# Fused four-layer graph network in raw Bass: GRU aggregation, hyperbolic layer, edge softmax and a five-round MLP, with hand-placed semaphores across five engines

A Trainium2 kernel in raw Bass, reviewed for correctness before it was run.

## The reference

~~~python
import numpy as np
import jax
import jax.numpy as jnp
def _softmax(x, axis=-1):
    return jax.nn.softmax(x, axis=axis)
def _gelu(x):
    return jax.nn.gelu(x, approximate=True)
def _silu(x):
    return jax.nn.silu(x)
def _sigmoid(x):
    return jax.nn.sigmoid(x)
def _layernorm(x, axis=-1, eps=1e-05):
    m = jnp.mean(x, axis=axis, keepdims=True)
    v = jnp.var(x, axis=axis, keepdims=True)
    return (x - m) / jnp.sqrt(v + eps)
def _scatter_add(tgt, idx, src, axis=0):
    return tgt.at[idx].add(src)
def _segment_sum(src, seg, n):
    return jax.ops.segment_sum(src, seg, n)
kernel_name = 'mk_adj_resnorm_d4_adj_r2_c7b944'
def setup_inputs(seed: int=0):
    np.random.seed(seed)
    _w = jnp.asarray
    def _rec_inputs():
        import jax
        import jax.numpy as jnp
        _gk = jax.random.key(seed)
        x = -0.0005207 + 1.001 * jax.random.normal(jax.random.fold_in(_gk, 1), (4096, 128), jnp.float32)
        _a = jax.random.bernoulli(jax.random.fold_in(_gk, 2), 0.000488281, (4096, 4096))
        _a = jnp.logical_or(_a, jnp.swapaxes(_a, -1, -2))
        _a = jnp.logical_or(_a, jnp.eye(4096, dtype=bool))
        _af = _a.astype(jnp.float32)
        _af = _af * jax.random.uniform(jax.random.fold_in(_gk, 3), (4096, 4096), jnp.float32, 0.05, 1)
        adj = _af
        return (x, adj)
    x, adj = _rec_inputs()
    def _L0_gnn_setup():
        import jax, jax.numpy as jnp
        import numpy as np
        N, DIM = (8192, 128)
        def _gru_cell(x, h, W_ih, W_hh, b_ih, b_hh):
            gi = x @ W_ih.T + b_ih
            gh = h @ W_hh.T + b_hh
            i_r, i_z, i_n = jnp.split(gi, 3, axis=-1)
            h_r, h_z, h_n = jnp.split(gh, 3, axis=-1)
            r = jax.nn.sigmoid(i_r + h_r)
            z = jax.nn.sigmoid(i_z + h_z)
            n = jnp.tanh(i_n + r * h_n)
            return (1.0 - z) * n + z * h
        key = jax.random.key(seed)
        ks = jax.random.split(key, 8)
        states = jax.random.normal(ks[0], (N, DIM), dtype=jnp.float32)
        adj = jax.random.uniform(ks[1], (N, N), dtype=jnp.float32)
        s = 1.0 / np.sqrt(DIM)
        W_msg = jax.random.uniform(ks[2], (DIM, DIM), minval=-s, maxval=s, dtype=jnp.float32)
        b_msg = jax.random.uniform(ks[3], (DIM,), minval=-s, maxval=s, dtype=jnp.float32)
        W_ih = jax.random.uniform(ks[4], (3 * DIM, DIM), minval=-s, maxval=s, dtype=jnp.float32)
        W_hh = jax.random.uniform(ks[5], (3 * DIM, DIM), minval=-s, maxval=s, dtype=jnp.float32)
        b_ih = jax.random.uniform(ks[6], (3 * DIM,), minval=-s, maxval=s, dtype=jnp.float32)
        b_hh = jax.random.uniform(ks[7], (3 * DIM,), minval=-s, maxval=s, dtype=jnp.float32)
        return {'states': states, 'adj': adj, 'W_msg': W_msg, 'b_msg': b_msg, 'W_ih': W_ih, 'W_hh': W_hh, 'b_ih': b_ih, 'b_hh': b_hh}
    _L0_gnn_all = _L0_gnn_setup()
    _L0_gnn_in = {k: v for k, v in _L0_gnn_all.items() if k in ('W_msg', 'b_msg', 'W_ih', 'W_hh', 'b_ih', 'b_hh')}
    del _L0_gnn_all
    def _L1_gnn_setup():
        import jax, jax.numpy as jnp
        import numpy as np
        EPS = 1e-07
        MAX_TANH = 1.0 - 1e-06
        def _norm(v):
            return jnp.maximum(jnp.linalg.norm(v, axis=-1, keepdims=True), EPS)
        def log_map_zero(y):
            n = _norm(y)
            return jnp.arctanh(jnp.clip(n, 0.0, MAX_TANH)) * y / n
        def exp_map_zero(v):
            n = _norm(v)
            return jnp.tanh(n) * v / n
        def h_add(x, y):
            xy = jnp.sum(x * y, axis=-1, keepdims=True)
            x2 = jnp.sum(x * x, axis=-1, keepdims=True)
            y2 = jnp.sum(y * y, axis=-1, keepdims=True)
            num = (1.0 + 2.0 * xy + y2) * x + (1.0 - x2) * y
            den = 1.0 + 2.0 * xy + x2 * y2
            return num / jnp.maximum(den, EPS)
        def h_mul(x, W):
            return exp_map_zero(log_map_zero(x) @ W)
        key = jax.random.key(seed)
        k1, k2, k3, k4 = jax.random.split(key, 4)
        N, F_IN, F_OUT = (4096, 128, 128)
        x = 0.05 * jax.random.normal(k1, (N, F_IN), dtype=jnp.float32)
        a = (jax.random.uniform(k2, (N, N)) < 0.01).astype(jnp.float32)
        adj = a / jnp.maximum(a.sum(axis=1, keepdims=True), 1.0)
        lim_e = np.sqrt(6.0 / (F_IN + F_IN)) * np.sqrt(2.0)
        lim_l = np.sqrt(6.0 / (2 * F_IN + F_OUT)) * np.sqrt(2.0)
        embed = jax.random.uniform(k3, (F_IN, F_IN), minval=-lim_e, maxval=lim_e, dtype=jnp.float32)
        layer = jax.random.uniform(k4, (2 * F_IN, F_OUT), minval=-lim_l, maxval=lim_l, dtype=jnp.float32)
        embed_bias = jnp.zeros((F_IN,), dtype=jnp.float32)
        layer_bias = jnp.zeros((F_OUT,), dtype=jnp.float32)
        return {'x': x, 'adj': adj, 'embed': embed, 'layer': layer, 'embed_bias': embed_bias, 'layer_bias': layer_bias}
    _L1_gnn_all = _L1_gnn_setup()
    _L1_gnn_in = {k: v for k, v in _L1_gnn_all.items() if k in ('embed', 'layer', 'embed_bias', 'layer_bias')}
    del _L1_gnn_all
    def _L2_gnn_setup():
        import jax, jax.numpy as jnp
        import numpy as np
        N = 4096
        D = 128
        DENSITY = 0.01
        NEG_INF = -1000000000.0
        key = jax.random.key(seed)
        k_emb, k_mask, k_vals, k_h = jax.random.split(key, 4)
        emb = jax.random.normal(k_emb, (N, D), dtype=jnp.float32)
        u = jax.random.uniform(k_mask, (N, N), dtype=jnp.float32)
        vals = jax.random.uniform(k_vals, (N, N), dtype=jnp.float32)
        adj = jnp.where(u < DENSITY, vals, 0.0)
        idx = jnp.arange(N)
        adj = adj.at[idx, idx].set(1.0)
        H_v = 0.1 * jax.random.normal(k_h, (D, 1), dtype=jnp.float32)
        return {'emb': emb, 'adj': adj, 'H_v': H_v}
    _L2_gnn_all = _L2_gnn_setup()
    _L2_gnn_in = {k: v for k, v in _L2_gnn_all.items() if k in ('H_v',)}
    del _L2_gnn_all
    def _L3_gnn_setup():
        import jax, jax.numpy as jnp
        import numpy as np
        NEG_SLOPE = 0.01
        N_U, N_V = (4096, 4096)
        U_F, V_F = (128, 128)
        HIDS = [128, 128]
        NUM_ROUNDS = 3
        def _glorot(key, fan_in, fan_out):
            lim = np.sqrt(6.0 / (fan_in + fan_out)).astype(np.float32)
            return jax.random.uniform(key, (fan_in, fan_out), jnp.float32, -lim, lim)
        def _mlp(x, W1, b1, W2, b2, W3, b3):
            a = jax.nn.leaky_relu
            x = a(x @ W1 + b1, NEG_SLOPE)
            x = a(x @ W2 + b2, NEG_SLOPE)
            return a(x @ W3 + b3, NEG_SLOPE)
        key = jax.random.key(seed)
        ks = jax.random.split(key, 12)
        inp = {'u_node_feats': jax.random.normal(ks[0], (N_U, U_F), jnp.float32), 'v_node_feats': jax.random.normal(ks[1], (N_V, V_F), jnp.float32), 'uv_adj_mat': jax.random.uniform(ks[2], (N_V, N_U), jnp.float32), 'vu_adj_mat': jax.random.uniform(ks[3], (N_U, N_V), jnp.float32)}
        dims_uv = [U_F] + HIDS + [V_F]
        dims_vu = [V_F] + HIDS + [U_F]
        k = 4
        for tag, dims in (('uv', dims_uv), ('vu', dims_vu)):
            for i in range(3):
                inp[f'{tag}_W{i + 1}'] = _glorot(ks[k], dims[i], dims[i + 1])
                k += 1
                inp[f'{tag}_b{i + 1}'] = jnp.zeros((dims[i + 1],), jnp.float32)
        return inp
    _L3_gnn_all = _L3_gnn_setup()
    _L3_gnn_in = {k: v for k, v in _L3_gnn_all.items() if k in ('v_node_feats', 'uv_W1', 'uv_b1', 'uv_W2', 'uv_b2', 'uv_W3', 'uv_b3', 'vu_W1', 'vu_b1', 'vu_W2', 'vu_b2', 'vu_W3', 'vu_b3')}
    del _L3_gnn_all
    return {'x': x, 'adj': adj, 'L0_gnn_W_msg': _L0_gnn_in['W_msg'], 'L0_gnn_b_msg': _L0_gnn_in['b_msg'], 'L0_gnn_W_ih': _L0_gnn_in['W_ih'], 'L0_gnn_W_hh': _L0_gnn_in['W_hh'], 'L0_gnn_b_ih': _L0_gnn_in['b_ih'], 'L0_gnn_b_hh': _L0_gnn_in['b_hh'], 'L1_gnn_embed': _L1_gnn_in['embed'], 'L1_gnn_layer': _L1_gnn_in['layer'], 'L1_gnn_embed_bias': _L1_gnn_in['embed_bias'], 'L1_gnn_layer_bias': _L1_gnn_in['layer_bias'], 'L2_gnn_H_v': _L2_gnn_in['H_v'], 'L3_gnn_v_node_feats': _L3_gnn_in['v_node_feats'], 'L3_gnn_uv_W1': _L3_gnn_in['uv_W1'], 'L3_gnn_uv_b1': _L3_gnn_in['uv_b1'], 'L3_gnn_uv_W2': _L3_gnn_in['uv_W2'], 'L3_gnn_uv_b2': _L3_gnn_in['uv_b2'], 'L3_gnn_uv_W3': _L3_gnn_in['uv_W3'], 'L3_gnn_uv_b3': _L3_gnn_in['uv_b3'], 'L3_gnn_vu_W1': _L3_gnn_in['vu_W1'], 'L3_gnn_vu_b1': _L3_gnn_in['vu_b1'], 'L3_gnn_vu_W2': _L3_gnn_in['vu_W2'], 'L3_gnn_vu_b2': _L3_gnn_in['vu_b2'], 'L3_gnn_vu_W3': _L3_gnn_in['vu_W3'], 'L3_gnn_vu_b3': _L3_gnn_in['vu_b3']}
def reference(x, adj, L0_gnn_W_msg, L0_gnn_b_msg, L0_gnn_W_ih, L0_gnn_W_hh, L0_gnn_b_ih, L0_gnn_b_hh, L1_gnn_embed, L1_gnn_layer, L1_gnn_embed_bias, L1_gnn_layer_bias, L2_gnn_H_v, L3_gnn_v_node_feats, L3_gnn_uv_W1, L3_gnn_uv_b1, L3_gnn_uv_W2, L3_gnn_uv_b2, L3_gnn_uv_W3, L3_gnn_uv_b3, L3_gnn_vu_W1, L3_gnn_vu_b1, L3_gnn_vu_W2, L3_gnn_vu_b2, L3_gnn_vu_W3, L3_gnn_vu_b3):
    import jax
    import jax.numpy as jnp
    def _L0_gnn_ref(states, adj, W_msg, b_msg, W_ih, W_hh, b_ih, b_hh):
        import jax, jax.numpy as jnp
        import numpy as np
        N, DIM = (8192, 128)
        def _gru_cell(x, h, W_ih, W_hh, b_ih, b_hh):
            gi = x @ W_ih.T + b_ih
            gh = h @ W_hh.T + b_hh
            i_r, i_z, i_n = jnp.split(gi, 3, axis=-1)
            h_r, h_z, h_n = jnp.split(gh, 3, axis=-1)
            r = jax.nn.sigmoid(i_r + h_r)
            z = jax.nn.sigmoid(i_z + h_z)
            n = jnp.tanh(i_n + r * h_n)
            return (1.0 - z) * n + z * h
        agg = adj @ states
        msg = jax.nn.relu(agg @ W_msg.T + b_msg)
        return _gru_cell(msg, states, W_ih, W_hh, b_ih, b_hh)
    def _L1_gnn_ref(x, adj, embed, layer, embed_bias, layer_bias):
        import jax, jax.numpy as jnp
        import numpy as np
        EPS = 1e-07
        MAX_TANH = 1.0 - 1e-06
        def _norm(v):
            return jnp.maximum(jnp.linalg.norm(v, axis=-1, keepdims=True), EPS)
        def log_map_zero(y):
            n = _norm(y)
            return jnp.arctanh(jnp.clip(n, 0.0, MAX_TANH)) * y / n
        def exp_map_zero(v):
            n = _norm(v)
            return jnp.tanh(n) * v / n
        def h_add(x, y):
            xy = jnp.sum(x * y, axis=-1, keepdims=True)
            x2 = jnp.sum(x * x, axis=-1, keepdims=True)
            y2 = jnp.sum(y * y, axis=-1, keepdims=True)
            num = (1.0 + 2.0 * xy + y2) * x + (1.0 - x2) * y
            den = 1.0 + 2.0 * xy + x2 * y2
            return num / jnp.maximum(den, EPS)
        def h_mul(x, W):
            return exp_map_zero(log_map_zero(x) @ W)
        h = h_mul(x, embed)
        h = h_add(h, embed_bias[None, :])
        neigh = exp_map_zero(adj @ log_map_zero(h))
        out = h_mul(jnp.concatenate((x, neigh), axis=1), layer)
        out = h_add(out, layer_bias[None, :])
        return out
    def _L2_gnn_ref(emb, adj, H_v):
        import jax, jax.numpy as jnp
        import numpy as np
        N = 4096
        D = 128
        DENSITY = 0.01
        NEG_INF = -1000000000.0
        s = (emb @ H_v)[:, 0]
        mask = adj != 0.0
        logits = jnp.where(mask, adj * s[None, :], NEG_INF)
        alpha = jax.nn.softmax(logits, axis=1)
        alpha = jnp.where(mask, alpha, 0.0)
        return alpha @ emb
    def _L3_gnn_ref(u_node_feats, v_node_feats, uv_adj_mat, vu_adj_mat, uv_W1, uv_b1, uv_W2, uv_b2, uv_W3, uv_b3, vu_W1, vu_b1, vu_W2, vu_b2, vu_W3, vu_b3):
        import jax, jax.numpy as jnp
        import numpy as np
        NEG_SLOPE = 0.01
        N_U, N_V = (4096, 4096)
        U_F, V_F = (128, 128)
        HIDS = [128, 128]
        NUM_ROUNDS = 3
        def _glorot(key, fan_in, fan_out):
            lim = np.sqrt(6.0 / (fan_in + fan_out)).astype(np.float32)
            return jax.random.uniform(key, (fan_in, fan_out), jnp.float32, -lim, lim)
        def _mlp(x, W1, b1, W2, b2, W3, b3):
            a = jax.nn.leaky_relu
            x = a(x @ W1 + b1, NEG_SLOPE)
            x = a(x @ W2 + b2, NEG_SLOPE)
            return a(x @ W3 + b3, NEG_SLOPE)
        u, v = (u_node_feats, v_node_feats)
        for _ in range(NUM_ROUNDS):
            v = _mlp(uv_adj_mat @ u, uv_W1, uv_b1, uv_W2, uv_b2, uv_W3, uv_b3)
            u = _mlp(vu_adj_mat @ v, vu_W1, vu_b1, vu_W2, vu_b2, vu_W3, vu_b3)
        return v
    x = _layernorm(x + _L0_gnn_ref(x, adj, L0_gnn_W_msg, L0_gnn_b_msg, L0_gnn_W_ih, L0_gnn_W_hh, L0_gnn_b_ih, L0_gnn_b_hh), axis=-1)
    x = _layernorm(x + _L1_gnn_ref(x, adj, L1_gnn_embed, L1_gnn_layer, L1_gnn_embed_bias, L1_gnn_layer_bias), axis=-1)
    x = _layernorm(x + _L2_gnn_ref(x, adj, L2_gnn_H_v), axis=-1)
    x = _layernorm(x + _L3_gnn_ref(x, L3_gnn_v_node_feats, adj, adj, L3_gnn_uv_W1, L3_gnn_uv_b1, L3_gnn_uv_W2, L3_gnn_uv_b2, L3_gnn_uv_W3, L3_gnn_uv_b3, L3_gnn_vu_W1, L3_gnn_vu_b1, L3_gnn_vu_W2, L3_gnn_vu_b2, L3_gnn_vu_W3, L3_gnn_vu_b3), axis=-1)
    return x
_drawn_inputs = setup_inputs
def setup_inputs(seed=0):
    import zlib
    import numpy as np
    out = dict(_drawn_inputs(seed))
    spreads = {'L1_gnn_embed_bias': (0.0, 0.8),
     'L1_gnn_layer_bias': (0.0, 0.8),
     'L3_gnn_uv_b1': (0.0, 0.1),
     'L3_gnn_uv_b2': (0.0, 0.1),
     'L3_gnn_uv_b3': (0.0, 0.1),
     'L3_gnn_vu_b1': (0.0, 0.1),
     'L3_gnn_vu_b2': (0.0, 0.1),
     'L3_gnn_vu_b3': (0.0, 0.1)}
    factors = {'L0_gnn_b_msg': 7.45, 'L0_gnn_b_hh': 4.601, 'L1_gnn_embed': 7.213}
    for name, (base, spread) in spreads.items():
        noise = np.random.default_rng([zlib.crc32(name.encode()), seed]).standard_normal(out[name].shape)
        drawn = base * np.exp(spread * noise) if base else spread * noise
        out[name] = jnp.asarray(drawn.astype(out[name].dtype))
    for name, factor in factors.items():
        out[name] = (out[name] * factor).astype(out[name].dtype)
    return out
~~~

## The kernel

A first version; none has passed the check yet.

The kernel runs all four residual graph layers in one program. It streams the transposed adjacency through an eight-chunk SBUF ring once per pass, for eight passes in all. TensorE aggregates one 512-node block into two alternating PSUM banks while the previous block's epilogue matmuls are slotted between its chunks. ScalarE evaluates gates, exponentials and small row functions, VectorE does the remaining arithmetic, and counted semaphores with loop-dependent thresholds order every hand-over.

~~~python
import concourse.bass as bass
from concourse import mybir
from contextlib import ExitStack
FP32 = mybir.dt.float32
ALU = mybir.AluOpType
ACT = mybir.ActivationFunctionType
AX = mybir.AxisListType
N, F = 4096, 128
P = 128
TILES = N // P
BW = 512
BLOCKS = N // BW
QT = BW // P
CHUNKS = TILES // QT
NEG = -1e9
EPS = 1e-7
MAX_TANH = 1.0 - 1e-6
LN_EPS = 1e-5
SLOPE = 0.01
GRU, HYPER, ATTN, MLP0, ROUNDS = 0, 1, 2, 3, 5
GRU_STEPS, HYPER_STEPS, ATTN_STEPS, MLP_STEPS, LAST_STEPS = 67, 51, 33, 1, 6
PASSES = MLP0 + ROUNDS
SMALL = {GRU: 6, HYPER: 6, ATTN: 1}
(W_MSG, W_IH, W_HH, W_EMBED, W_TOP, W_BOT, W_UV, W_VU, W_ALL) = (0, 1, 4, 7, 8, 9, 10, 13, 16)
(C_MSG, C_IH, C_HH, C_UV, C_VU, C_ALL) = (0, 1, 4, 7, 9, 11)
R_EMBED, R_LAYER, R_HV, R_UV, R_VU, R_ALL = range(6)
class Steps:
    def __init__(self, engine, sem):
        self.engine, self.sem, self.base, self.n = engine, sem, 0, 0
    def then(self, instruction):
        self.n += 1
        instruction.then_inc(self.sem, 1)
        self.engine.wait_ge(self.sem, self.base + self.n)
    def loop(self, first, end, steps, body):
        start = self.base + self.n
        with self.engine.Fori(first, end) as b:
            self.base, self.n = (b - first) * steps + start, 0
            body(b)
            assert self.n == steps, self.n
        self.base, self.n = start + (end - first) * steps, 0
def small_before(layer, b):
    at = {GRU: 0, HYPER: SMALL[GRU] * BLOCKS, ATTN: (SMALL[GRU] + SMALL[HYPER]) * BLOCKS,
          PASSES - 1: (SMALL[GRU] + SMALL[HYPER] + SMALL[ATTN]) * BLOCKS}[layer]
    return b * SMALL.get(layer, 1) + at
def build(nc, adj, x_nodes, x_feats, weights, columns, rows, out):
    with ExitStack() as ctx:
        def sb(name, *shape):
            return ctx.enter_context(nc.sbuf_tensor(name, [P, *shape], FP32))
        def sem(name):
            return ctx.enter_context(nc.semaphore(name))
        ring = sb("ring", CHUNKS, QT, BW)
        nodes = [sb(f"nodes{i}", TILES, F) for i in range(4)]
        x_in, x_gru, lifted, top_part = nodes
        x_hyper, x_attn = x_gru, lifted
        rounds = [x_attn, x_in, x_gru, x_in, x_gru]
        written = [x_in, x_gru, x_in, x_gru, None]
        xT = sb("xT", N)
        w = sb("w", W_ALL, P)
        cols = sb("cols", C_ALL)
        bias_rz = sb("bias_rz", 2)
        brow = sb("brow", R_ALL, F)
        ident = sb("ident", P)
        ones = sb("ones", P)
        score = sb("score", TILES)
        x_sq = sb("x_sq", TILES)
        bias_sq = sb("bias_sq", 2)
        aggT = sb("aggT", BW)
        sqT = sb("sqT", BW)
        t = [sb(f"t{i}", BW) for i in range(6)]
        big = sb("big", QT, BW)
        valid = sb("valid", 2, BW)
        mx = sb("mx", QT, BW)
        stats = sb("stats", QT, 6)
        mv = sb("mv", QT, 2)
        s_in = sb("s_in", 2 * QT)
        s_out = sb("s_out", 2 * QT)
        sc = sb("sc", 24, QT)
        acc = ctx.enter_context(nc.psum_tensor("acc", [P, 2, BW], FP32))
        epi = ctx.enter_context(nc.psum_tensor("epi", [P, 6, BW], FP32))
        e = [epi[:, i, :] for i in range(6)]
        adj_loaded = [sem(f"adj_loaded{c}") for c in range(CHUNKS)]
        adj_used = sem("adj_used")
        params_loaded = sem("params_loaded")
        feats_loaded = sem("feats_loaded")
        consts_ready = sem("consts_ready")
        bias_ready = sem("bias_ready")
        agg_copied = sem("agg_copied")
        mm_done = sem("mm_done")
        act_part = sem("act_part")
        dve_part = sem("dve_part")
        gate_lin = sem("gate_lin")
        gate_new = sem("gate_new")
        gate_rz = sem("gate_rz")
        ln_out = sem("ln_out")
        w_copied = sem("w_copied")
        top_copied = sem("top_copied")
        small_asked, small_done = sem("small_asked"), sem("small_done")
        nodes_ready = sem("nodes_ready")
        hidden_lin = sem("hidden_lin")
        max_ready, max_turned = sem("max_ready"), sem("max_turned")
        maxcol_ready, maxrow_ready = sem("maxcol_ready"), sem("maxrow_ready")
        shifted = sem("shifted")
        probs_ready = sem("probs_ready")
        out_ready, out_stored = sem("out_ready"), sem("out_stored")
        dve_steps, pool_steps = sem("dve_steps"), sem("pool_steps")
        SLOTS = {GRU: 5, HYPER: 1, ATTN: 1}
        def mm_before(p, b):
            per = [SLOTS.get(k, 3) for k in range(PASSES)]
            return b * per[p] + sum(per[:p]) * BLOCKS
        block = ctx.enter_context(nc.Block())
        @block.sync
        def _(sp):
            sp.dma_start(w[:, :, :], weights).then_inc(params_loaded, 16)
            sp.dma_start(cols[:, :], columns).then_inc(params_loaded, 16)
            sp.dma_start(brow[:, :, :].rearrange("p r f -> p (r f)"),
                         rows.to_broadcast([P, R_ALL * F])).then_inc(params_loaded, 16)
            def load(g, b, c, first=False):
                if not first:
                    sp.wait_ge(adj_used, (g - 1) * CHUNKS + c + 1)
                sp.dma_start(ring[:, c, :, :], adj[b, c]).then_inc(adj_loaded[c], 16)
            sp.dma_start(x_in[:, 0:QT, :], x_nodes[:, 0:QT, :]).then_inc(feats_loaded, 16)
            for c in range(CHUNKS):
                load(0, 0, c, first=True)
                if c == 0:
                    sp.dma_start(x_in[:, QT:, :], x_nodes[:, QT:, :]).then_inc(feats_loaded, 16)
            sp.dma_start(xT[:, :], x_feats).then_inc(feats_loaded, 16)
            for p in range(PASSES):
                with sp.Fori(0 if p else 1, BLOCKS) as b:
                    for c in range(CHUNKS):
                        load(b + p * BLOCKS, b, c)
            sp.wait_ge(out_stored, 16 * BLOCKS)
        @block.gpsimd
        def _(pool):
            steps = Steps(pool, pool_steps)
            steps.then(nc.gpsimd.memset(ident[:, :], 0.0))
            nc.gpsimd.affine_select(out=ident[:, :], in_=ident[:, :], compare_op=ALU.not_equal,
                                    fill=1.0, base=0, pattern=[[-1, P]],
                                    channel_multiplier=1).then_inc(consts_ready, 1)
            nc.gpsimd.memset(ones[:, :], 1.0).then_inc(consts_ready, 1)
            def store(b):
                pool.wait_ge(out_ready, b + 1)
                nc.gpsimd.dma_start(out[:, bass.ds(b * QT, QT), :],
                                    top_part[:, bass.ds(b * QT, QT), :]).then_inc(out_stored, 16)
            with pool.Fori(0, BLOCKS) as b:
                store(b)
        @block.tensor
        def _(pe):
            def mm(o, lhsT, rhs, start=True, stop=True):
                return nc.tensor.matmul(o, lhsT, rhs, start=start, stop=stop)
            def weight(k):
                return w[:, k, :]
            def gru_msg(b):
                pe.wait_ge(agg_copied, b + 1)
                mm(e[0][:, :], weight(W_MSG), aggT[:, :]).then_inc(mm_done, 1)
            def gru_gates(b):
                pe.wait_ge(act_part, b * 2 + 1)
                feats = xT[:, bass.ds(b * BW, BW)]
                for g in range(2):
                    mm(e[1 + g][:, :], weight(W_IH + g), t[0][:, :], stop=False)
                    mm(e[1 + g][:, :], weight(W_HH + g), feats, start=False)
                mm(e[3][:, :], weight(W_IH + 2), t[0][:, :])
                mm(e[4][:, :], weight(W_HH + 2), feats).then_inc(mm_done, 1)
            def to_nodes(dst, src, done):
                for q in range(QT):
                    last = nc.tensor.transpose(dst[:, q * P:(q + 1) * P],
                                               src[:, q * P:(q + 1) * P], ident[:, :])
                last.then_inc(done, 1)
            def gru_turn(b):
                pe.wait_ge(dve_part, b + 1)
                to_nodes(e[5], t[3], mm_done)
            def gru_turn_back(b):
                pe.wait_ge(ln_out, b + 1)
                to_nodes(e[0], t[4], mm_done)
            def gru_embed(b):
                pe.wait_ge(act_part, b * 2 + 2)
                for k, o in ((W_EMBED, e[1]), (W_TOP, e[2])):
                    for q in range(QT):
                        s = slice(q * P, (q + 1) * P)
                        last = mm(o[:, s], t[5][:, s], weight(k))
                last.then_inc(mm_done, 1)
            def hyper_out(b):
                pe.wait_ge(agg_copied, b + (BLOCKS + 1))
                for q in range(QT):
                    s = slice(q * P, (q + 1) * P)
                    mm(e[0][:, s], aggT[:, s], weight(W_BOT))
                for q in range(QT):
                    last = mm(e[1][:, q:q + 1], sqT[:, q * P:(q + 1) * P], ones[:, 0:1])
                last.then_inc(mm_done, 1)
            def attn_turn(b):
                pe.wait_ge(dve_part, b + (BLOCKS + 1))
                to_nodes(e[4], t[0], mm_done)
            def mlp_slots(r):
                k = (W_UV, W_VU)[r % 2]
                n = r * BLOCKS
                def first(b):
                    pe.wait_ge(agg_copied, b + (MLP0 * BLOCKS + n + 1))
                    mm(e[0][:, :], weight(k), aggT[:, :]).then_inc(mm_done, 1)
                def second(b):
                    pe.wait_ge(dve_part, 2 * b + (2 * BLOCKS + 2 * n + 1))
                    mm(e[1][:, :], weight(k + 1), t[0][:, :]).then_inc(mm_done, 1)
                def third(b):
                    pe.wait_ge(dve_part, 2 * b + (2 * BLOCKS + 2 * n + 2))
                    for q in range(QT):
                        s = slice(q * P, (q + 1) * P)
                        last = mm(e[2][:, s], t[1][:, s], weight(k + 2))
                    last.then_inc(mm_done, 1)
                return {0: first, 2: second, 4: third}
            slots = [{0: gru_msg, 1: gru_gates, 3: gru_turn, 5: gru_turn_back, 6: gru_embed},
                     {0: hyper_out}, {1: attn_turn}]
            slots += [mlp_slots(r) for r in range(ROUNDS)]
            def run_slot(p, b, c):
                if c in slots[p]:
                    slots[p][c](b)
            def before_block(g, b):
                if not (isinstance(b, int) and g < 2):
                    pe.wait_ge(agg_copied, g - 1)
            def aggregate(p, value, b, bank, before, first=False):
                g = b + p * BLOCKS
                before_block(g, b)
                for c in range(CHUNKS):
                    if p and first:
                        pe.wait_ge(nodes_ready, (p - 1) * BLOCKS + c + 1)
                    pe.wait_ge(adj_loaded[c], g * 16 + 16)
                    for q in range(QT):
                        j = c * QT + q
                        last = mm(acc[:, bank, :], value[:, j, :], ring[:, c, q, :],
                                  start=j == 0, stop=j == TILES - 1)
                    last.then_inc(adj_used, 1)
                    if before:
                        run_slot(*before, c)
            def attend(b, bank, before):
                pe.wait_ge(max_ready, b + 1)
                to_nodes(e[2], mx[:, 0, :], max_turned)
                pe.wait_ge(maxcol_ready, b + 1)
                to_nodes(e[3], t[1], maxrow_ready)
                before_block(b + ATTN * BLOCKS, b)
                for c in range(CHUNKS):
                    pe.wait_ge(probs_ready, b * CHUNKS + (c + 1))
                    for q in range(QT):
                        j = c * QT + q
                        flags = dict(start=j == 0, stop=j == TILES - 1)
                        mm(acc[:, bank, :], x_hyper[:, j, :], ring[:, c, q, :], **flags)
                        last = mm(e[bank][:, :], ones[:, :], ring[:, c, q, :], **flags)
                    last.then_inc(adj_used, 1)
                    if before:
                        run_slot(*before, c)
            pe.wait_ge(params_loaded, 48)
            pe.wait_ge(consts_ready, 2)
            pe.wait_ge(feats_loaded, 48)
            for p in range(PASSES):
                value = [x_in, lifted, x_hyper, *rounds][p]
                def one(b, bank, before, first=False):
                    if p == ATTN:
                        attend(b, bank, before)
                    else:
                        aggregate(p, value, b, bank, before, first)
                if p == ATTN:
                    for c in range(CHUNKS):
                        run_slot(HYPER, BLOCKS - 1, c)
                    one(0, 0, None)
                else:
                    one(0, 0, (p - 1, BLOCKS - 1) if p else None, first=True)
                with pe.Fori(0, (BLOCKS - 2) // 2) as i:
                    for k in (1, 2):
                        one(i * 2 + k, k % 2, (p, i * 2 + (k - 1)))
                one(BLOCKS - 1, (BLOCKS - 1) % 2, (p, BLOCKS - 2))
            for c in range(CHUNKS):
                run_slot(PASSES - 1, BLOCKS - 1, c)
        @block.scalar
        def _(act):
            def aggregated(p, b):
                act.wait_ge(adj_used, (b + p * BLOCKS) * CHUNKS + CHUNKS)
            def small(layer, b, k, func):
                act.wait_ge(small_asked, small_before(layer, b) + k)
                nc.scalar.activation(s_out[:, :], s_in[:, :], func).then_inc(small_done, 1)
            def gru(b):
                aggregated(GRU, b)
                nc.scalar.activation(aggT[:, :], acc[:, b % 2, :], ACT.Copy).then_inc(agg_copied, 1)
                act.wait_ge(mm_done, mm_before(GRU, b) + 1)
                nc.scalar.activation(t[0][:, :], e[0][:, :], ACT.Relu,
                                     bias=cols[:, C_MSG:C_MSG + 1]).then_inc(act_part, 1)
                act.wait_ge(mm_done, mm_before(GRU, b) + 2)
                for g in range(2):
                    last = nc.scalar.activation(t[1 + g][:, :], e[1 + g][:, :], ACT.Sigmoid,
                                                bias=bias_rz[:, g:g + 1])
                last.then_inc(gate_rz, 1)
                act.wait_ge(gate_lin, b + 1)
                nc.scalar.activation(t[3][:, :], t[1][:, :], ACT.Tanh,
                                     bias=cols[:, C_IH + 2:C_IH + 3]).then_inc(gate_new, 1)
                small(GRU, b, 1, ACT.Sqrt)
                act.wait_ge(ln_out, b + 1)
                nc.scalar.activation(x_gru[:, bass.ds(b * QT, QT), :].rearrange("p q f -> p (q f)"),
                                     t[4][:, :], ACT.Copy)
                act.wait_ge(mm_done, mm_before(GRU, b) + 4)
                nc.scalar.activation(t[5][:, :], e[0][:, :], ACT.Copy).then_inc(act_part, 1)
                act.wait_ge(mm_done, mm_before(GRU, b) + 5)
                nc.scalar.activation(t[0][:, :], e[1][:, :], ACT.Copy).then_inc(w_copied, 1)
                nc.scalar.activation(top_part[:, bass.ds(b * QT, QT), :].rearrange("p q f -> p (q f)"),
                                     e[2][:, :], ACT.Copy).then_inc(top_copied, 1)
                for k, func in enumerate((ACT.Sqrt, ACT.Ln, ACT.Tanh, ACT.Sqrt, ACT.Ln)):
                    small(GRU, b, k + 2, func)
            def hyper(b):
                aggregated(HYPER, b)
                nc.scalar.activation(aggT[:, :], acc[:, b % 2, :], ACT.Copy)
                nc.scalar.activation(sqT[:, :], acc[:, b % 2, :], ACT.Square).then_inc(agg_copied, 1)
                for k, func in enumerate((ACT.Sqrt, ACT.Tanh, ACT.Sqrt, ACT.Ln, ACT.Tanh, ACT.Sqrt)):
                    small(HYPER, b, k + 1, func)
            def attn(b, before=None):
                for c in range(CHUNKS):
                    act.wait_ge(shifted, b * CHUNKS + (c + 1))
                    nc.scalar.activation(ring[:, c, :, :], ring[:, c, :, :],
                                         ACT.Exp).then_inc(probs_ready, 1)
                    if c == 4 and before is not None:
                        small(ATTN, before, 1, ACT.Sqrt)
            def mlp(r, b):
                p = MLP0 + r
                aggregated(p, b)
                nc.scalar.activation(aggT[:, :], acc[:, b % 2, :], ACT.Copy).then_inc(agg_copied, 1)
                for k in range(2):
                    act.wait_ge(mm_done, mm_before(p, b) + (k + 1))
                    c = (C_UV, C_VU)[r % 2] + k
                    nc.scalar.activation(t[2 + k][:, :], e[k][:, :], ACT.Identity,
                                         bias=cols[:, c:c + 1]).then_inc(hidden_lin, 1)
                if p == PASSES - 1:
                    small(p, b, 1, ACT.Sqrt)
            act.wait_ge(params_loaded, 48)
            act.wait_ge(bias_ready, 1)
            with act.Fori(0, BLOCKS) as b:
                gru(b)
            with act.Fori(0, BLOCKS) as b:
                hyper(b)
            attn(0)
            with act.Fori(1, BLOCKS) as b:
                attn(b, b - 1)
            small(ATTN, BLOCKS - 1, 1, ACT.Sqrt)
            for r in range(ROUNDS):
                with act.Fori(0, BLOCKS) as b:
                    mlp(r, b)
        @block.vector
        def _(dve):
            v = nc.vector
            steps = Steps(dve, dve_steps)
            then = steps.then
            row = [sc[:, k, :] for k in range(24)]
            A, B, C, R, Q = row[:5]
            HALF = slice(0, QT)
            REST = slice(QT, 2 * QT)
            def at(buffer, b):
                return buffer[:, bass.ds(b * QT, QT), :]
            def tiles(x):
                return x[:, :].rearrange("p (q f) -> p q f", q=QT)
            def per_row(x):
                return x.unsqueeze(2).to_broadcast([P, QT, F])
            def per_feature(k):
                return brow[:, k, :].unsqueeze(1).to_broadcast([P, QT, F])
            def tt(o, a, b, op):
                return v.tensor_tensor(o, a, b, op)
            def ts(o, a, s1, s2, op0, op1=None):
                return v.tensor_scalar(o, a, s1, s2, op0, *([op1] if op1 is not None else []))
            def stt(o, a, s, b, op0, op1):
                return v.scalar_tensor_tensor(o, a, s, b, op0, op1)
            def ask(layer, b, k, instruction):
                instruction.then_inc(small_asked, 1)
                dve.wait_ge(small_done, small_before(layer, b) + k)
            def layernorm(y, o, layer, b, k, done):
                for q in range(QT):
                    last = v.bn_stats(stats[:, q, :], y[:, q, :])
                then(last)
                for q in range(QT):
                    last = v.bn_aggr(mv[:, q, :], stats[:, q, :])
                then(last)
                ask(layer, b, k, ts(s_in[:, HALF], mv[:, :, 1], LN_EPS, None, ALU.add))
                then(v.reciprocal(row[5], s_out[:, HALF]))
                for q in range(QT):
                    last = ts(o[:, q, :], y[:, q, :], mv[:, q, 0:1], row[5][:, q:q + 1],
                              ALU.subtract, ALU.mult)
                done(last)
            def atanh_over(n, o, layer, b, k):
                c, u, lg, small, sq, near = row[6:12]
                then(ts(c, n, MAX_TANH, None, ALU.min))
                ts(u, c, -1.0, 1.0, ALU.mult, ALU.add)
                then(tt(sq, c, c, ALU.mult))
                then(v.reciprocal(u, u))
                ask(layer, b, k, stt(s_in[:, HALF], c, 1.0, u, ALU.add, ALU.mult))
                then(ts(small, sq, 1 / 9, 1 / 7, ALU.mult, ALU.add))
                for term in (1 / 5, 1 / 3, 1.0):
                    then(tt(small, small, sq, ALU.mult))
                    then(ts(small, small, term, None, ALU.add))
                then(tt(small, small, c, ALU.mult))
                then(ts(lg, s_out[:, HALF], 0.5, None, ALU.mult))
                then(tt(small, small, lg, ALU.subtract))
                then(ts(near, c, 0.125, None, ALU.is_lt))
                then(tt(small, small, near, ALU.mult))
                then(tt(lg, lg, small, ALU.add))
                then(v.reciprocal(u, n))
                then(tt(o, lg, u, ALU.mult))
            def mobius(y, root, bias, layer, b, k):
                nu, th, x2, xy, den = row[12:17]
                then(tt(nu, C, root, ALU.mult))
                then(ts(nu, nu, EPS, None, ALU.max))
                ask(layer, b, k, v.tensor_copy(s_in[:, HALF], nu))
                then(v.reciprocal(nu, nu))
                then(tt(th, s_out[:, HALF], C, ALU.mult))
                then(tt(th, th, nu, ALU.mult))
                then(tt(x2, th, th, ALU.mult))
                then(tt(x2, x2, Q, ALU.mult))
                then(stt(xy, th, 2.0, R, ALU.mult, ALU.mult))
                then(ts(xy, xy, 1.0, None, ALU.add))
                then(stt(den, x2, bias_sq[:, bias:bias + 1], xy, ALU.mult, ALU.add))
                then(ts(den, den, EPS, None, ALU.max))
                then(v.reciprocal(den, den))
                then(ts(xy, xy, bias_sq[:, bias:bias + 1], None, ALU.add))
                then(tt(xy, xy, th, ALU.mult))
                then(tt(A, xy, den, ALU.mult))
                then(ts(x2, x2, -1.0, 1.0, ALU.mult, ALU.add))
                then(tt(B, x2, den, ALU.mult))
            def moved(y, o, scratch, bias):
                tt(tiles(o), tiles(y), per_row(A), ALU.mult)
                then(tt(tiles(scratch), per_feature(bias), per_row(B), ALU.mult))
                then(tt(o[:, :], o[:, :], scratch[:, :], ALU.add))
            def gru(b):
                feats = xT[:, bass.ds(b * BW, BW)]
                dve.wait_ge(gate_rz, b + 1)
                then(stt(t[1][:, :], e[4][:, :], cols[:, C_HH + 2:C_HH + 3], t[1][:, :],
                         ALU.add, ALU.mult))
                tt(t[1][:, :], t[1][:, :], e[3][:, :], ALU.add).then_inc(gate_lin, 1)
                dve.wait_ge(gate_new, b + 1)
                then(tt(t[1][:, :], feats, t[3][:, :], ALU.subtract))
                then(tt(t[1][:, :], t[1][:, :], t[2][:, :], ALU.mult))
                then(tt(t[1][:, :], t[1][:, :], t[3][:, :], ALU.add))
                tt(t[3][:, :], feats, t[1][:, :], ALU.add).then_inc(dve_part, 1)
                dve.wait_ge(mm_done, mm_before(GRU, b) + 3)
                layernorm(tiles(e[5]), tiles(t[4]), GRU, b, 1, lambda i: i.then_inc(ln_out, 1))
                dve.wait_ge(w_copied, b + 1)
                dve.wait_ge(ln_out, b + 1)
                tt(t[5][:, :], t[4][:, :], t[4][:, :], ALU.mult)
                tt(t[2][:, :], t[0][:, :], t[0][:, :], ALU.mult)
                then(tt(tiles(t[3]), tiles(t[0]), per_feature(R_EMBED), ALU.mult))
                v.tensor_reduce(s_in[:, HALF], tiles(t[5]), AX.X, ALU.add)
                v.tensor_reduce(R, tiles(t[3]), AX.X, ALU.add)
                then(v.tensor_reduce(Q, tiles(t[2]), AX.X, ALU.add))
                v.tensor_copy(x_sq[:, bass.ds(b * QT, QT)], s_in[:, HALF])
                ask(GRU, b, 2, v.tensor_copy(s_in[:, REST], Q))
                norm, root = row[17], row[18]
                ts(norm, s_out[:, HALF], EPS, None, ALU.max)
                then(v.tensor_copy(root, s_out[:, REST]))
                atanh_over(norm, C, GRU, b, 3)
                mobius(t[0], root, 0, GRU, b, 4)
                moved(t[0], t[1], t[2], R_EMBED)
                then(tt(t[2][:, :], t[1][:, :], t[1][:, :], ALU.mult))
                v.tensor_reduce(s_in[:, HALF], tiles(t[2]), AX.X, ALU.add).then_inc(small_asked, 1)
                dve.wait_ge(small_done, small_before(GRU, b) + 5)
                then(ts(norm, s_out[:, HALF], EPS, None, ALU.max))
                atanh_over(norm, C, GRU, b, 6)
                tt(at(lifted, b), tiles(t[1]), per_row(C), ALU.mult).then_inc(nodes_ready, 1)
            def hyper(b):
                dve.wait_ge(mm_done, mm_before(HYPER, b) + 1)
                qa, na, beta, root = row[17], row[18], row[19], row[20]
                v.tensor_copy(qa, e[1][:, 0:QT])
                ask(HYPER, b, 1, v.tensor_copy(s_in[:, HALF], e[1][:, 0:QT]))
                then(ts(na, s_out[:, HALF], EPS, None, ALU.max))
                ask(HYPER, b, 2, v.tensor_copy(s_in[:, HALF], na))
                then(v.reciprocal(na, na))
                then(tt(beta, s_out[:, HALF], na, ALU.mult))
                tt(tiles(t[0]), tiles(e[0]), per_row(beta), ALU.mult)
                then(tt(qa, qa, beta, ALU.mult))
                dve.wait_ge(top_copied, b + 1)
                tt(tiles(t[0]), tiles(t[0]), at(top_part, b), ALU.add)
                then(tt(qa, qa, beta, ALU.mult))
                tt(s_in[:, HALF], qa, x_sq[:, bass.ds(b * QT, QT)], ALU.add)
                tt(t[1][:, :], t[0][:, :], t[0][:, :], ALU.mult)
                then(tt(tiles(t[2]), tiles(t[0]), per_feature(R_LAYER), ALU.mult))
                v.tensor_reduce(R, tiles(t[2]), AX.X, ALU.add)
                then(v.tensor_reduce(Q, tiles(t[1]), AX.X, ALU.add))
                ask(HYPER, b, 3, v.tensor_copy(s_in[:, REST], Q))
                ts(na, s_out[:, HALF], EPS, None, ALU.max)
                then(v.tensor_copy(root, s_out[:, REST]))
                atanh_over(na, C, HYPER, b, 4)
                mobius(t[0], root, 1, HYPER, b, 5)
                moved(t[0], t[1], t[2], R_LAYER)
                then(tt(tiles(t[1]), tiles(t[1]), at(x_gru, b), ALU.add))
                layernorm(tiles(t[1]), tiles(t[2]), HYPER, b, 6, then)
                v.tensor_copy(at(x_hyper, b), tiles(t[2]))
                then(tt(tiles(t[3]), tiles(t[2]), per_feature(R_HV), ALU.mult))
                v.tensor_reduce(score[:, bass.ds(b * QT, QT)], tiles(t[3]), AX.X,
                                ALU.add).then_inc(nodes_ready, 1)
            def logits(b, c):
                dve.wait_ge(adj_loaded[c], b * 16 + (ATTN * BLOCKS + 1) * 16)
                chunk = ring[:, c, :, :]
                then(ts(big[:, :, :], chunk, 0.0, NEG, ALU.is_equal, ALU.mult))
                for q in range(QT):
                    j = c * QT + q
                    last = stt(ring[:, c, q, :], ring[:, c, q, :], score[:, j:j + 1], big[:, q, :],
                               ALU.mult, ALU.add)
                then(last)
                if c == 0:
                    then(v.tensor_copy(mx[:, :, :], chunk))
                else:
                    then(tt(mx[:, :, :], mx[:, :, :], chunk, ALU.max))
            def maxima(b):
                then(tt(mx[:, 0:2, :], mx[:, 0:2, :], mx[:, 2:4, :], ALU.max))
                tt(mx[:, 0, :], mx[:, 0, :], mx[:, 1, :], ALU.max).then_inc(max_ready, 1)
                dve.wait_ge(max_turned, b + 1)
                then(v.tensor_reduce(row[0], tiles(e[2]), AX.X, ALU.max))
                v.tensor_copy(tiles(t[1]), per_row(row[0])).then_inc(maxcol_ready, 1)
                dve.wait_ge(maxrow_ready, b + 1)
                then(ts(valid[:, b % 2, :], e[3][:, :], NEG, None, ALU.is_gt))
            def shift(b, c):
                tt(ring[:, c, :, :], ring[:, c, :, :],
                   e[3][:, :].unsqueeze(1).to_broadcast([P, QT, BW]),
                   ALU.subtract).then_inc(shifted, 1)
            def attended(b):
                dve.wait_ge(adj_used, b * CHUNKS + (ATTN * BLOCKS + 1) * CHUNKS)
                then(v.reciprocal(t[2][:, :], epi[:, b % 2, :]))
                then(tt(t[2][:, :], t[2][:, :], valid[:, b % 2, :], ALU.mult))
                tt(t[0][:, :], acc[:, b % 2, :], t[2][:, :], ALU.mult).then_inc(agg_copied, 1)
            def attn_norm(b):
                dve.wait_ge(mm_done, mm_before(ATTN, b) + 1)
                then(tt(tiles(t[3]), tiles(e[4]), at(x_hyper, b), ALU.add))
                layernorm(tiles(t[3]), at(x_attn, b), ATTN, b, 1,
                          lambda i: i.then_inc(nodes_ready, 1))
            def attn(b, before=None, after=None):
                for c in range(CHUNKS):
                    shift(b, c)
                    if before is not None:
                        if c == 1:
                            attended(before)
                        if c == 4:
                            attn_norm(before)
                    if after is not None and c >= 3:
                        logits(after, c - 3)
                if after is not None:
                    for c in range(CHUNKS - 3, CHUNKS):
                        logits(after, c)
                    maxima(after)
            def leaky(o, x):
                return stt(o, x, SLOPE, x, ALU.mult, ALU.max)
            def mlp(r, b):
                p = MLP0 + r
                for k in range(2):
                    dve.wait_ge(hidden_lin, 2 * b + (2 * r * BLOCKS + k + 1))
                    leaky(t[k][:, :], t[2 + k][:, :]).then_inc(dve_part, 1)
                dve.wait_ge(mm_done, mm_before(p, b) + 3)
                then(tt(tiles(t[4]), tiles(e[2]), per_feature((R_UV, R_VU)[r % 2]), ALU.add))
                if p < PASSES - 1:
                    leaky(at(written[r], b), tiles(t[4])).then_inc(nodes_ready, 1)
                else:
                    then(leaky(t[5][:, :], t[4][:, :]))
                    then(tt(tiles(t[5]), tiles(t[5]), at(x_attn, b), ALU.add))
                    layernorm(tiles(t[5]), at(top_part, b), p, b, 1,
                              lambda i: i.then_inc(out_ready, 1))
            dve.wait_ge(params_loaded, 48)
            v.tensor_tensor(bias_rz[:, :], cols[:, C_IH:C_IH + 2], cols[:, C_HH:C_HH + 2], ALU.add)
            v.memset(s_in[:, :], 1.0)
            for k, r in enumerate((R_EMBED, R_LAYER)):
                then(tt(t[k][:, 0:F], brow[:, r, :], brow[:, r, :], ALU.mult))
                last = v.tensor_reduce(bias_sq[:, k:k + 1], t[k][:, 0:F], AX.X, ALU.add)
            last.then_inc(bias_ready, 1)
            dve.wait_ge(bias_ready, 1)
            dve.wait_ge(feats_loaded, 48)
            steps.loop(0, BLOCKS, GRU_STEPS, gru)
            steps.loop(0, BLOCKS, HYPER_STEPS, hyper)
            dve.wait_ge(nodes_ready, (HYPER + 1) * BLOCKS)
            for c in range(CHUNKS):
                logits(0, c)
            maxima(0)
            attn(0, after=1)
            steps.loop(1, BLOCKS - 1, ATTN_STEPS, lambda b: attn(b, b - 1, b + 1))
            attn(BLOCKS - 1, BLOCKS - 2)
            attended(BLOCKS - 1)
            attn_norm(BLOCKS - 1)
            for r in range(ROUNDS):
                steps.loop(0, BLOCKS, MLP_STEPS if r < ROUNDS - 1 else LAST_STEPS,
                           lambda b: mlp(r, b))
def kernel(x, adj, L0_gnn_W_msg, L0_gnn_b_msg, L0_gnn_W_ih, L0_gnn_W_hh, L0_gnn_b_ih, L0_gnn_b_hh,
           L1_gnn_embed, L1_gnn_layer, L1_gnn_embed_bias, L1_gnn_layer_bias, L2_gnn_H_v,
           L3_gnn_v_node_feats, L3_gnn_uv_W1, L3_gnn_uv_b1, L3_gnn_uv_W2, L3_gnn_uv_b2,
           L3_gnn_uv_W3, L3_gnn_uv_b3, L3_gnn_vu_W1, L3_gnn_vu_b1, L3_gnn_vu_W2, L3_gnn_vu_b2,
           L3_gnn_vu_W3, L3_gnn_vu_b3):
    import numpy as np
    import concourse.bacc as bacc
    from concourse.bass_utils import run_bass_kernel_spmd
    def a(v):
        return np.asarray(v)
    adj_blocks = a(adj).reshape(BLOCKS, BW, CHUNKS, QT, P).transpose(0, 2, 4, 3, 1)
    xs = a(x)
    weights = np.concatenate(
        [a(L0_gnn_W_msg).T, a(L0_gnn_W_ih).T, a(L0_gnn_W_hh).T, a(L1_gnn_embed),
         a(L1_gnn_layer)[:F], a(L1_gnn_layer)[F:], a(L3_gnn_uv_W1), a(L3_gnn_uv_W2),
         a(L3_gnn_uv_W3), a(L3_gnn_vu_W1), a(L3_gnn_vu_W2), a(L3_gnn_vu_W3)], axis=1)
    columns = np.stack(
        [a(L0_gnn_b_msg), *a(L0_gnn_b_ih).reshape(3, F), *a(L0_gnn_b_hh).reshape(3, F),
         a(L3_gnn_uv_b1), a(L3_gnn_uv_b2), a(L3_gnn_vu_b1), a(L3_gnn_vu_b2)], axis=1)
    rows = np.concatenate([a(L1_gnn_embed_bias), a(L1_gnn_layer_bias), a(L2_gnn_H_v)[:, 0],
                           a(L3_gnn_uv_b3), a(L3_gnn_vu_b3)])[None, :]
    arrays = {
        "adj": adj_blocks, "x_nodes": xs.reshape(TILES, P, F).transpose(1, 0, 2),
        "x_feats": xs.T, "weights": weights.reshape(F, W_ALL, P), "columns": columns, "rows": rows,
    }
    arrays = {f"in_{k}": np.ascontiguousarray(v) for k, v in arrays.items()}
    nc = bacc.Bacc("TRN2", target_bir_lowering=False, num_devices=1)
    args = [nc.dram_tensor(k, v.shape, FP32, kind="ExternalInput").ap() for k, v in arrays.items()]
    args.append(nc.dram_tensor("out", (P, TILES, F), FP32, kind="ExternalOutput").ap())
    build(nc, *args)
    r = run_bass_kernel_spmd(nc, [arrays], core_ids=[0])
    return np.ascontiguousarray(np.asarray(r.results[0]["out"]).transpose(1, 0, 2)).reshape(N, F)
~~~

## The check

The check is the build for the chip, then a run in the instruction-level simulator with its race detector on. The run must end, and the outputs must be finite and agree with the reference within bounds. The ways it can end:

A. it passes
B. a data race: two accesses to the same memory (SBUF, PSUM or DRAM) that nothing orders, a PSUM bank conflict among them
C. a semaphore race: a wait that different increments can meet, or an increment or clear that is not ordered with a wait and can change what the wait sees
D. deadlock or hang: instructions wait on each other for ever, whether the build finds the cycle, the simulator stops, or the run times out
E. NaN or inf turns up in an output or on the way
F. wrong values: finite, but they differ from the reference by more than the check allows
G. a read of memory that was never written or still holds another tile's data, or an access out of bounds
H. the build refuses the kernel: no space, an operand or instruction that the hardware rules do not allow, or a check of the builder such as low-precision accumulation
I. the chip stops the program with an error

## The review, before the run

**Space.** SBUF comes to about 192.4 KiB per partition (ring 64, nodes 64, `xT` 16, `t` 12, `w` 8, `big` 8, `mx` 8, the rest small). The Trainium skill's "SBUF — State Buffer" page gives about 208 KiB usable. PSUM is `acc` 2 + `epi` 6 = 8 banks, exactly full.

**Step counts.** GRU is 10 + 18 + 17 + 2 + 2 + 18 = 67. HYPER is 8 + 18 + 17 + 2 + 1 + 4 + 1 = 51. ATTN is 2 + 4 + 24 + 3 = 33. MLP is 1, and the last round 6. All match the asserted constants.

**Ring.** Each `adj_loaded[c]` has one load in flight. A reload waits for `(g - 1) * CHUNKS + c + 1`. Safe.

**`acc` banks.** `agg_copied >= g - 1` means block g-2 was evacuated, and eight blocks per pass keep the parity. Safe.

**`small_asked` / `small_done`.** 6, 6, 1 and 1 per block on both sides, with functions in the same order. The unused half of `s_in` starts at 1.0 and later holds positive `Q`, so `Ln` stays finite.

**`mm_done`.** 5, 1, 1, then 3 per block, as `mm_before` assumes.

**GRU PSUM.** `e[0]` to `e[5]` are each released through `act_part`, `dve_part` or `ln_out` before the next write.

**Layouts and numerics.** The adjacency transpose, weight order, Möbius coefficients, `atanh` clip and max broadcast through two transposes agree with the reference.

**GRU scratch, block b to b+1.**
- `t[0]`, `t[2]`: the last VectorE reads precede request 5 or 6, which ScalarE waits for. Safe.
- `t[3]`: the next `Tanh` waits for `gate_lin`. Safe.
- `t[4]`, `t[5]`: covered by `w_copied` and `ln_out`. Safe.
- `t[1]`: not covered.

VectorE's last GRU instruction is `tt(at(lifted, b), tiles(t[1]), per_row(C), ALU.mult).then_inc(nodes_ready, 1)`. It comes after request 6 has been answered and the rest of `atanh_over` has run. ScalarE's `small(GRU, b, 6)` therefore learns nothing about this read.

ScalarE then enters trip b+1. It waits on `adj_used`, on `mm_done` slot 1 and on `mm_done` slot 2, and writes `t[1]` with the first `Sigmoid`.

PE's waits leading to that slot are `adj_loaded`, `agg_copied`, `act_part` and, from block b, `dve_part` and `ln_out`. Those VectorE signals were all posted before the `lifted` read. `nodes_ready` is not waited for inside pass 0, and `gate_lin` of b+1 comes after the sigmoid.

So VectorE's read of `t[1]` for block 0 and ScalarE's write of `t[1]` for block 1 have no path between them. In time the read probably finishes first, because message and gate matmuls stand in between. That is latency, not ordering, and a happens-before detector reports it on ScalarE's second trip. At b = 6 the following PE block does wait on `nodes_ready`, but only for 2 by the gate slot, so that pair is unordered too.

**A second fault, later.** `attn_turn` waits for `dve_part >= b + (BLOCKS + 1)`, that is 9 for block 0. `dve_part` is incremented only in `gru` (8 in all) and in `mlp`. `attended` ends in `.then_inc(agg_copied, 1)` alone. The MLP thresholds start at `2 * BLOCKS`, so eight ATTN increments were assumed.

PE would stop in block 1, slot 1, with the count at 8. VectorE would then stop in `attn_norm(0)` on `mm_done >= 49`. This is a certain hang if the run gets that far, but GRU block 1 comes two passes earlier.

**ATTN and MLP otherwise.** `e[bank]`, `mx`, `valid`, the node buffers and the hidden tiles are ordered once the missing count is supplied.

**Build.** `b % 2` as a register index into PSUM on ScalarE and VectorE is the least familiar construct.

**Least trust:** reuse of `t[1]` across GRU trips. Next is `dve_part` in the attention pass. D wins if the detector reports only at the end or goes by simulated time.

A 2%, B 57%, C 2%, D 33%, E 1%, F 1%, G 1%, H 3%, I 0%.

Forecast: B.

## The result

The version failed with a data race.

~~~text
RaceCondition: Single-core race (core 0)
WRITE(t1) without proper synchronization with prior op READ(t1) which is DVE instruction #101, but this WRITE is only synchronized with DVE instructions through #85.
Prior Instruction I-3613 : DVE TensorTensor out=[dt.float32@nodes2_set:R[DVE_tmp_3618][[4096, 128], [1, 512]]] in=[dt.float32@t1_set:[[512, 128], [1, 512]], dt.float32@sc_set+8:[[96, 128], [1, 4], [0, 128]]] op=AluOpType.mult  update:S[nodes_ready]++1
Current Instruction I-2918 : ACT Activation wait:S[mm_done]>=R[Activation_tmp_2915] out=[dt.float32@t1_set:[[512, 128], [1, 512]]] in=[dt.float32@epi_set+512:[[3072, 128], [1, 512]], dt.float32@bias_rz_set:[[2, 128], [1, 1]], 1, 0] func=ActivationFunctionType.Sigmoid 
~~~

## The repair

A later version passed the same check. Against the failing version:

~~~diff
--- before.py
+++ after.py
@@ -18,7 +18,6 @@
 LN_EPS = 1e-5
 SLOPE = 0.01
 GRU, HYPER, ATTN, MLP0, ROUNDS = 0, 1, 2, 3, 5
-GRU_STEPS, HYPER_STEPS, ATTN_STEPS, MLP_STEPS, LAST_STEPS = 67, 51, 33, 1, 6
 PASSES = MLP0 + ROUNDS
 SMALL = {GRU: 6, HYPER: 6, ATTN: 1}
 (W_MSG, W_IH, W_HH, W_EMBED, W_TOP, W_BOT, W_UV, W_VU, W_ALL) = (0, 1, 4, 7, 8, 9, 10, 13, 16)
@@ -26,18 +25,14 @@
 R_EMBED, R_LAYER, R_HV, R_UV, R_VU, R_ALL = range(6)
 class Steps:
     def __init__(self, engine, sem):
-        self.engine, self.sem, self.base, self.n = engine, sem, 0, 0
+        self.engine, self.sem, self.n = engine, sem, 0
     def then(self, instruction):
         self.n += 1
         instruction.then_inc(self.sem, 1)
-        self.engine.wait_ge(self.sem, self.base + self.n)
-    def loop(self, first, end, steps, body):
-        start = self.base + self.n
-        with self.engine.Fori(first, end) as b:
-            self.base, self.n = (b - first) * steps + start, 0
-            body(b)
-            assert self.n == steps, self.n
-        self.base, self.n = start + (end - first) * steps, 0
+        self.engine.wait_ge(self.sem, self.n)
+    def restart(self):
+        self.engine.sem_clear(self.sem)
+        self.n = 0
 def small_before(layer, b):
     at = {GRU: 0, HYPER: SMALL[GRU] * BLOCKS, ATTN: (SMALL[GRU] + SMALL[HYPER]) * BLOCKS,
           PASSES - 1: (SMALL[GRU] + SMALL[HYPER] + SMALL[ATTN]) * BLOCKS}[layer]
@@ -187,7 +182,7 @@
                     last = mm(e[1][:, q:q + 1], sqT[:, q * P:(q + 1) * P], ones[:, 0:1])
                 last.then_inc(mm_done, 1)
             def attn_turn(b):
-                pe.wait_ge(dve_part, b + (BLOCKS + 1))
+                pe.wait_ge(agg_copied, b + (ATTN * BLOCKS + 1))
                 to_nodes(e[4], t[0], mm_done)
             def mlp_slots(r):
                 k = (W_UV, W_VU)[r % 2]
@@ -196,10 +191,10 @@
                     pe.wait_ge(agg_copied, b + (MLP0 * BLOCKS + n + 1))
                     mm(e[0][:, :], weight(k), aggT[:, :]).then_inc(mm_done, 1)
                 def second(b):
-                    pe.wait_ge(dve_part, 2 * b + (2 * BLOCKS + 2 * n + 1))
+                    pe.wait_ge(dve_part, 2 * b + (BLOCKS + 2 * n + 1))
                     mm(e[1][:, :], weight(k + 1), t[0][:, :]).then_inc(mm_done, 1)
                 def third(b):
-                    pe.wait_ge(dve_part, 2 * b + (2 * BLOCKS + 2 * n + 2))
+                    pe.wait_ge(dve_part, 2 * b + (BLOCKS + 2 * n + 2))
                     for q in range(QT):
                         s = slice(q * P, (q + 1) * P)
                         last = mm(e[2][:, s], t[1][:, s], weight(k + 2))
@@ -270,12 +265,18 @@
         def _(act):
             def aggregated(p, b):
                 act.wait_ge(adj_used, (b + p * BLOCKS) * CHUNKS + CHUNKS)
+            def temps_free(p, b):
+                if p < PASSES - 1:
+                    act.wait_ge(nodes_ready, b + p * BLOCKS)
+                else:
+                    act.wait_ge(out_ready, b)
             def small(layer, b, k, func):
                 act.wait_ge(small_asked, small_before(layer, b) + k)
                 nc.scalar.activation(s_out[:, :], s_in[:, :], func).then_inc(small_done, 1)
             def gru(b):
                 aggregated(GRU, b)
                 nc.scalar.activation(aggT[:, :], acc[:, b % 2, :], ACT.Copy).then_inc(agg_copied, 1)
+                temps_free(GRU, b)
                 act.wait_ge(mm_done, mm_before(GRU, b) + 1)
                 nc.scalar.activation(t[0][:, :], e[0][:, :], ACT.Relu,
                                      bias=cols[:, C_MSG:C_MSG + 1]).then_inc(act_part, 1)
@@ -316,6 +317,7 @@
                 p = MLP0 + r
                 aggregated(p, b)
                 nc.scalar.activation(aggT[:, :], acc[:, b % 2, :], ACT.Copy).then_inc(agg_copied, 1)
+                temps_free(p, b)
                 for k in range(2):
                     act.wait_ge(mm_done, mm_before(p, b) + (k + 1))
                     c = (C_UV, C_VU)[r % 2] + k
@@ -558,20 +560,29 @@
             last.then_inc(bias_ready, 1)
             dve.wait_ge(bias_ready, 1)
             dve.wait_ge(feats_loaded, 48)
-            steps.loop(0, BLOCKS, GRU_STEPS, gru)
-            steps.loop(0, BLOCKS, HYPER_STEPS, hyper)
+            with dve.Fori(0, BLOCKS) as b:
+                steps.restart()
+                gru(b)
+            with dve.Fori(0, BLOCKS) as b:
+                steps.restart()
+                hyper(b)
             dve.wait_ge(nodes_ready, (HYPER + 1) * BLOCKS)
+            steps.restart()
             for c in range(CHUNKS):
                 logits(0, c)
             maxima(0)
             attn(0, after=1)
-            steps.loop(1, BLOCKS - 1, ATTN_STEPS, lambda b: attn(b, b - 1, b + 1))
+            with dve.Fori(1, BLOCKS - 1) as b:
+                steps.restart()
+                attn(b, b - 1, b + 1)
+            steps.restart()
             attn(BLOCKS - 1, BLOCKS - 2)
             attended(BLOCKS - 1)
             attn_norm(BLOCKS - 1)
             for r in range(ROUNDS):
-                steps.loop(0, BLOCKS, MLP_STEPS if r < ROUNDS - 1 else LAST_STEPS,
-                           lambda b: mlp(r, b))
+                with dve.Fori(0, BLOCKS) as b:
+                    steps.restart()
+                    mlp(r, b)
 def kernel(x, adj, L0_gnn_W_msg, L0_gnn_b_msg, L0_gnn_W_ih, L0_gnn_W_hh, L0_gnn_b_ih, L0_gnn_b_hh,
            L1_gnn_embed, L1_gnn_layer, L1_gnn_embed_bias, L1_gnn_layer_bias, L2_gnn_H_v,
            L3_gnn_v_node_feats, L3_gnn_uv_W1, L3_gnn_uv_b1, L3_gnn_uv_W2, L3_gnn_uv_b2,
~~~

## Which parts matter

Each of these was run through the same check:

- only the part of the repair at lines 190 to 202 (from `pe.wait_ge(dve_part, b + (BLOCKS + 1))`) of the failing version: failed with a data race, as before
- only the part of the repair at lines 273 to 279 (from `def small(layer, b, k, func):`) of the failing version: deadlocked ("DeadlockException: Deadlock detected! / simulate(): machine quiescent with 14 timeline(s) still parked — deadlock: /   core 0 I-1384: parked on DeviceAcquire { device: Engine { engine: PE, component: WAIT_STAGE }, role: OTHER, parts: DeviceParts { mask: 65535, mode: 0 } }")
- the repair without its part at lines 21 to 21 (from `GRU_STEPS, HYPER_STEPS, ATTN_STEPS, MLP_STEPS, LAST_STEPS = 67, 51, 33`) of the failing version: passed the check
- the repair without its part at lines 190 to 202 (from `pe.wait_ge(dve_part, b + (BLOCKS + 1))`) of the failing version: deadlocked ("DeadlockException: Deadlock detected! / simulate(): machine quiescent with 14 timeline(s) still parked — deadlock: /   core 0 I-1384: parked on DeviceAcquire { device: Engine { engine: PE, component: WAIT_STAGE }, role: OTHER, parts: DeviceParts { mask: 65535, mode: 0 } }")

## Why

**The two accesses.** The read is VectorE's last GRU instruction: `tt(at(lifted, b), tiles(t[1]), per_row(C), ALU.mult).then_inc(nodes_ready, 1)`. The write is ScalarE's gate activation into `t[1 + g]` with `g = 0`. The tool prints the same pair: a `TensorTensor` from `t1_set` into `nodes2_set` (`lifted`), and a `Sigmoid` from `epi_set+512`, which is `e[1]`.

**The numbers in the message.** Count VectorE instructions from 1, leaving out waits.
- The set-up has 6, and the gate arithmetic brings the count to 12.
- The layer norm ends at 26, and the squares, reductions and copies end at 36.
- The first `atanh_over` ends at 56, `mobius` at 74 and `moved` at 77.
- The square and its reduction are 78 and 79, and the `EPS` clamp is 80.
- In the second `atanh_over` the request to ScalarE is the fifth instruction, number 85. Fifteen more follow, up to 100.
- The read of `t[1]` is number 101.

Both numbers therefore belong to trip 0. The write is in ScalarE's trip 1, since a later trip would already be ordered after later requests.

**Why the order stops at 85.** ScalarE's last wait on VectorE in trip 0 is `small(GRU, 0, 6)`, met by instruction 85. Before its next `Sigmoid` it waits only on `adj_used` and `mm_done`. TensorE's waits behind those counts rest on VectorE signals no later than 85. `gate_lin` is waited for after the `Sigmoid`. The read's own signal, `nodes_ready`, has no waiter on this path.

**What cures it.** `temps_free(GRU, b)` waits for `nodes_ready >= b` before ScalarE's first write to any `t` tile of trip b. In trip 1 that count is posted by the racing read itself, so this is real ordering and does not merely silence the check. It adds no cycle: once ScalarE has answered request 6 in trip b-1, VectorE reaches the read of block b-1 with no further wait on another engine. The part at lines 273 to 279, which holds the helper and the GRU call, was run alone. The race was gone and a deadlock followed.

**The second fault.** `attn_turn` waits for `dve_part >= b + (BLOCKS + 1)`, which is 9 for block 0.
- In TensorE's order, `attn_turn(0)` is in slot 1 of attention block 1.
- In VectorE's order, `gru` posts 8, attention posts none, `attn_norm(0)` comes next, and the first MLP increment lies after it.
- `attn_norm(0)` waits for `mm_done >= 49`, which `attn_turn(0)` posts.

So TensorE waits for an increment behind VectorE's wait, and VectorE waits for TensorE. The repair waits on `agg_copied >= b + 17`, posted by the write of `t[0]` in `attended`. It also lowers the MLP base from `2 * BLOCKS` to `BLOCKS`. Without this part the repair deadlocks; with this part alone the race remains. The deadlock text as printed names TensorE's wait stage and no semaphore, so the semaphore comes from reading.

**The rest.** Keeping the step constants on line 21 still passed, so their removal is irrelevant. `restart()` with `sem_clear` has no bearing on this pair. With only lines 273 to 279 changed, the run with the old `Steps` parked on I-1384, the id also printed for the repair without lines 190 to 202, so by reading the old `Steps` got through both earlier passes. `temps_free` in `mlp` seems redundant, because TensorE's waits on `nodes_ready` and `dve_part` already order those tiles.

The two parts together, without the rest, were not run. Reading suggests they suffice.

## On a chip

The missing order is real: "Trainium Architecture — The Big Picture" says engines run in parallel, synchronise only through semaphores, and that unsynchronised access to the same memory is a real hazard. If the `Sigmoid` overtook the read, the overtaken elements of `lifted` would silently hold gate values scaled by `C` in place of scaled node features. Nothing shown tells how often that would happen, since the matmuls in between delay the write.

## The review in hindsight

The review named the exact pair, the trip and the letter. The deciding step was listing, for each GRU scratch tile, the last VectorE read and the ScalarE wait that covers it. That left `t[1]: not covered`, because the `lifted` read comes after request 6 and `nodes_ready` is not waited for in pass 0. The tool's #85 and #101 are that request and that read.

It also kept latency apart from ordering: "That is latency, not ordering". It did not close the pair merely because matmuls stand in between.

The second fault was found too, by counting `dve_part`: 8 posted against 9 awaited. It was placed after the race in execution order, which the runs of parts bear out. Its remark that the remaining attention and MLP buffers are ordered fits the repaired run. That run also carries an extra MLP wait and the step restarts, so the remark is not confirmed separately. No real flaw in the reasoning shows.

## What to carry to other kernels

When a scratch tile is reused across loop trips, find the last reader on each engine in trip b and the wait by which each engine's first writer in trip b+1 learns of that read. A handshake answered earlier in the same trip does not cover reads that come after it. Count every semaphore's increments across all passes before trusting a threshold with a base offset, because a phase that posts fewer than assumed can leave the wait unmet and deadlock the kernel. Removing one fault can expose the next, so rerun after each repair.
